# A change to a kernel

A Trainium2 kernel in Tile for eight cores. Each change is traced through the code before it is run; then its result is given, and at the end why.

## The inputs

From the reference program:

~~~python
kernel_name = 'mk_adaln_d1_jaxref_r2_8eb56f'
_drawn_inputs = setup_float32
def setup_float32(seed: int=0):
    np.random.seed(seed)
    _w = jnp.asarray
    def _L0_attn_setup():
        import jax, jax.numpy as jnp
        import numpy as np
        DIM = 512
        EPS = 1e-12
        def _rmsnorm(x, gamma):
            norm = jnp.sqrt(jnp.sum(x * x, axis=-1, keepdims=True))
            scale = jnp.asarray(np.sqrt(x.shape[-1]), x.dtype)
            return x / jnp.maximum(norm, EPS) * scale * gamma
        key = jax.random.key(0)
        k1, k2, k3 = jax.random.split(key, 3)
        b, n, d = (2, 2048, DIM)
        x = jax.random.normal(k1, (b, n, d), dtype=jnp.float32)
        w_qkva = jax.random.normal(k2, (3 * d, d), dtype=jnp.float32) * (1.0 / np.sqrt(d))
        gamma = jnp.ones((d,), dtype=jnp.float32)
        return {'x': x, 'gamma': gamma, 'w_qkva': w_qkva}
    _L0_attn_in = _L0_attn_setup()
    def _L0_ffn_setup():
        import jax, jax.numpy as jnp
        import numpy as np
        K = 2
        CAP_FACTOR = 1.25
        key = jax.random.key(0)
        ks = jax.random.split(key, 6)
        B, T, C, H, E = (8, 1024, 512, 2048, 8)
        return {'x': jax.random.normal(ks[0], (B, T, C), dtype=jnp.float32), 'Wr': jax.random.normal(ks[1], (C, E), dtype=jnp.float32) * 0.02, 'W1': jax.random.normal(ks[2], (E, C, H), dtype=jnp.float32) * 0.02, 'b1': jax.random.normal(ks[3], (E, H), dtype=jnp.float32) * 0.02, 'W2': jax.random.normal(ks[4], (E, H, C), dtype=jnp.float32) * 0.02, 'b2': jax.random.normal(ks[5], (E, C), dtype=jnp.float32) * 0.02}
    _L0_ffn_in = _L0_ffn_setup()
    _L0_c = _w((lambda *s: np.random.randn(*s).astype(np.float32) * 0.05)(4, 512))
    _L0_wmod = _w((lambda *s: np.random.randn(*s).astype(np.float32) * 0.05)(512, 6 * 512) * 512 ** (-0.5))
    _d = {'L0_attn_x': _L0_attn_in['x'], 'L0_attn_gamma': _L0_attn_in['gamma'], 'L0_attn_w_qkva': _L0_attn_in['w_qkva'], 'L0_ffn_Wr': _L0_ffn_in['Wr'], 'L0_ffn_W1': _L0_ffn_in['W1'], 'L0_ffn_b1': _L0_ffn_in['b1'], 'L0_ffn_W2': _L0_ffn_in['W2'], 'L0_ffn_b2': _L0_ffn_in['b2'], 'L0_c': _L0_c, 'L0_wmod': _L0_wmod}
    _x0 = _d['L0_attn_x']
    _d['L0_attn_x'] = jax.random.normal(jax.random.fold_in(jax.random.key(0), 1), (4, 2048, 512), dtype=_x0.dtype)
    del _x0
    return _d
def setup_float32(seed=0):
    import zlib
    import numpy as np
    out = dict(_drawn_inputs(seed))
    spreads = {'L0_attn_gamma': (1.0, 0.2)}
    factors = {'L0_ffn_Wr': 4.154,
     'L0_ffn_W1': 4.39,
     'L0_ffn_b1': 8.0,
     'L0_ffn_W2': 3.63,
     'L0_ffn_b2': 26.619}
    for name, (base, spread) in spreads.items():
        noise = np.random.default_rng([zlib.crc32(name.encode()), seed]).standard_normal(out[name].shape)
        drawn = base * np.exp(spread * noise) if base else spread * noise
        out[name] = jnp.asarray(drawn.astype(out[name].dtype))
    for name, factor in factors.items():
        out[name] = (out[name] * factor).astype(out[name].dtype)
    return out
def setup_inputs():
    return {k: jnp.asarray(v).astype(jnp.bfloat16) for k, v in setup_float32(0).items()}
~~~

## The kernel

This version passes the check below. Parts that the changes do not touch are left out, as marked.

~~~python
import numpy as np
import concourse.bass as bass
from concourse import mybir
F32 = mybir.dt.float32
F16 = mybir.dt.float16
BF16 = mybir.dt.bfloat16
I32 = mybir.dt.int32
ACT = mybir.ActivationFunctionType
ALU = mybir.AluOpType
AX = mybir.AxisListType
NB, T, D, E, H, CAP = 4, 2048, 512, 8, 2048, 320
NC = 8
TL = T // NC
SP = 107
NS = 3 * SP
ALL = ("core_a", "core_b", "hbm")
def input_shard_spec():
    return {
        "L0_attn_x": (None, ALL, None),
        "L0_ffn_W1": (ALL, None, None),
        "L0_ffn_b1": (ALL, None),
        "L0_ffn_W2": (ALL, None, None),
        "L0_ffn_b2": (ALL, None),
    }
def _tables():
    p = np.arange(128)
    t = np.arange(TL)
    f16, f32 = np.float16, np.float32
    r = np.arange(8)
    h128 = np.zeros((128, 128 + 2 * TL), f16)
    h128[:, 0:128] = np.eye(128)
    for j in range(2):
        h128[:, 128 + j * TL : 128 + (j + 1) * TL] = 2 * p[:, None] + j <= t[None, :]
    f128 = np.zeros((128, 128 + 8 + 8 + 3), f32)
    f128[:, 0:128] = np.eye(128)
    f128[:, 128:136] = r * NS - 1.0
    f128[:, 136:144] = -1e-6 * r
    f128[:SP, 144:147] = 3 * np.arange(SP)[:, None] + np.arange(3)[None, :]
    f8 = np.broadcast_to((3 * np.arange(SP)[None, :] + np.arange(3)[:, None]).reshape(1, NS), (8, NS)).astype(f32).copy()
    h8 = np.zeros((8, 17), f16)
    h8[:, 0:8] = r[:, None] < r[None, :]
    h8[:, 8:16] = r[:, None] <= r[None, :]
    h8[:, 16] = 256.0 * r
    core = np.zeros((8, 128, 104), f32)
    for c in range(8):
        m = np.zeros((8, 8), f32)
        m[:, 0:4] = ((r > 0) & (r < c))[:, None]
        m[:, 4:8] = (r < c)[:, None]
        n = np.zeros((4, 8), f32)
        n[:] = (r > 0) & (r >= c)
        core[c, :, 0:64] = m.reshape(64)
        core[c, :, 64:96] = n.reshape(32)
        core[c, :, 96:104] = r < c
    return dict(h128=h128, f128=f128, f8=f8, h8=h8, core=core)
def kernel(tc, ins, outs):
    nc = tc.nc
    V, S, G, PE = nc.vector, nc.scalar, nc.gpsimd, nc.tensor
    out = outs[0]
    x_in, gamma, wqkva = ins["L0_attn_x"], ins["L0_attn_gamma"], ins["L0_attn_w_qkva"]
    wr_in, w1_in, b1_in = ins["L0_ffn_Wr"], ins["L0_ffn_W1"], ins["L0_ffn_b1"]
    w2_in, b2_in, c_in, wmod_in = ins["L0_ffn_W2"], ins["L0_ffn_b2"], ins["L0_c"], ins["L0_wmod"]
    tb = {k: nc.inline_tensor(v, name="tbl_" + k) for k, v in _tables().items()}
    Xd = [nc.dram_tensor(f"xd{b}", [8, 128, 1024], F16) for b in range(NB)]
    Yd = [nc.dram_tensor(f"yd{b}", [8, SP, 3 * D], BF16) for b in range(NB)]
    Od = [nc.dram_tensor(f"od{b}", [8, 128, 1024], BF16) for b in range(NB)]
# ... lines 66 to 69 left out
    ):
        ev = [K.tile([8, 8, 128], F32, name=f"ev{b}") for b in range(NB)]
        incs = [K.tile([8, TL], F16, name=f"inc{b}") for b in range(NB)]
        tots = [K.tile([8, 8], F32, name=f"tots{b}") for b in range(NB)]
        shared = [z[:] for z in ev + incs + tots] + [z[:] for z in Xd + Yd + Od]
        pid = nc.sync.partition_id()
        xt = [K.tile([128, 2, D], BF16, name=f"x{b}") for b in range(NB)]
        def load(name, shape, dt, src, **kw):
            t_ = K.tile(shape, dt, name=name, **kw)
            nc.sync.dma_start(out=t_[:], in_=src)
            return t_
        def loadx(b):
            nc.sync.dma_start(out=xt[b][:], in_=x_in[b].rearrange("(p j) d -> p j d", j=2))
        wraw = K.tile([128, 12, D], BF16, name="wraw", tag="w2")
        wqv = wqkva.rearrange("(m p) d -> p m d", p=128)
        def loadw(g):
            nc.sync.dma_start(out=wraw[:, 4 * g : 4 * g + 4, :], in_=wqv[:, 4 * g : 4 * g + 4, :])
        loadx(0)
        crow = load("crow", [4, D], BF16, c_in[:, :])
        h128 = load("h128", [128, 128 + 2 * TL], F16, tb["h128"][:, :])
        gT0 = load("gT0", [128, 4], BF16, gamma.rearrange("(k p) -> p k", p=128))
        wmv = wmod_in.rearrange("(k p) n -> p k n", p=128)
        wma = K.tile([128, 4, 1024], BF16, name="wma", tag="h1")
        nc.sync.dma_start(out=wma[:], in_=wmv[:, :, 0:1024])
        loadw(2)
        loadw(1)
# ... lines 96 to 98 left out
        wmb = K.tile([128, 4, 2048], BF16, name="wmb", tag="w1")
        nc.sync.dma_start(out=wmb[:], in_=wmv[:, :, 1024:3072])
        coret = K.tile([128, 104], F32, name="coret")
        nc.sync.dma_start(out=coret[:], in_=tb["core"][bass.ds(pid, 1), :, :].rearrange("o p f -> (o p) f"))
        loadx(2)
        wr0 = load("wr0", [128, 4, 8], BF16, wr_in.rearrange("(k p) e -> p k e", p=128))
        f8 = load("f8", [8, NS], F32, tb["f8"][:, :])
        h8 = load("h8", [8, 17], F16, tb["h8"][:, :])
        b1T0 = load("b1T0", [128, 16], BF16, b1_in[0].rearrange("(k p) -> p k", p=128))
        b2T0 = load("b2T0", [128, 4], BF16, b2_in[0].rearrange("(k p) -> p k", p=128))
        loadx(3)
        id16, U = h128[:, 0:128], h128[:, 128:].rearrange("p (j t) -> p j t", j=2)
        ident, rowadd, tie, slotv = f128[:, 0:128], f128[:, 128:136], f128[:, 136:144], f128[0:SP, 144:147]
        cM = coret[:, 0:64].rearrange("p (r i) -> p r i", r=8)
        cN = coret[:, 64:96].rearrange("p (i r) -> p i r", i=4)
        cB = coret[:, 96:104]
        ones32 = K.tile([128, 128], F32, name="ones32")
        zeros = K.tile([128, TL], F32, name="zeros")
        mhalf = K.tile([128, 2], F32, name="mhalf")
        idb = K.tile([128, 128], BF16, name="idb")
        gT = K.tile([128, 4], F32, name="gT")
# ... lines 120 to 122 left out
        scT = K.tile([128, 4, 4], F16, name="scT")
        scB = K.tile([128, 4, 4, 128], F16, name="scB")
        modT = K.tile([128, 24, 4], F32, name="modT")
        Abc = K.tile([128, NB, D], F16, name="Abc")
        Sbc = K.tile([128, NB, D], F16, name="Sbc")
        wT = K.tile([128, 4, 3 * D], F16, name="wT")
        gaT = K.tile([128, 4, 4], F32, name="gaT")
        gbT = K.tile([128, 4, 4], F32, name="gbT")
        gbb = K.tile([128, 4, 4], F32, name="gbb")
        A2s = K.tile([128, 4, 4], F32, name="A2s")
        b1T = K.tile([128, 16], F32, name="b1T")
        b2T = K.tile([128, 4], F32, name="b2T")
        wrf = K.tile([128, 4, NB, 8], F32, name="wrf")
        wx = K.tile([128, 4, NB, 2, 8], F16, name="wx")
        wg = K.tile([128, 4, NB, 2, 8], F16, name="wg")
        wsum = K.tile([128, NB, 8], F32, name="wsum")
        cst = K.tile([128, NB, 8], F32, name="cst")
        x1 = [K.tile([128, 2, D], F32, name=f"x1_{b}") for b in range(NB)]
        st = [dict() for _ in range(NB)]
        def silu_c():
            sig = K.tile([4, D], F32, name="sigc")
            S.activation(sig[:], crow[:], ACT.Sigmoid)
            V.tensor_copy(idb[:], id16)
            sc = K.tile([4, D], F16, name="sc")
            V.tensor_tensor(sc[:], crow[:], sig[:], ALU.mult)
            pt = P.tile([128, 4, 4], F16, name="tpc", tag="sm")
            for k in range(4):
                PE.transpose(pt[:, k, :], sc[:, k * 128 : (k + 1) * 128], id16[0:4, 0:4])
            V.tensor_copy(scT[:], pt[:])
            V.tensor_copy(scB[:], scT[:].unsqueeze(3).to_broadcast([128, 4, 4, 128]))
            V.tensor_copy(gT[:], gT0[:])
        def modbc(b):
            for n in range(2):
                pm = P.tile([128, D], F32, name="pmb", tag="mm", bufs=4)
                for k in range(4):
                    PE.matmul(pm[:], scB[:, k, b, :], wma[:, k, n * D : (n + 1) * D], start=k == 0, stop=k == 3)
                if n == 0:
                    S.copy(Sbc[:, b, :], pm[:])
                else:
                    S.activation(Abc[:, b, :], pm[:], ACT.Identity, bias=ones32[:, 0:1])
        def w_transposes(g):
            for h in range(2):
                pw = P.tile([128, 2, 4, 128], BF16, name="pw", tag="tp")
                for i in range(2):
                    k = 2 * h + i
                    for m in range(4):
                        PE.transpose(pw[:, i, m, :], wraw[:, 4 * g + m, k * 128 : (k + 1) * 128], idb[:])
                for i in range(2):
                    k = 2 * h + i
                    dst, src = wT[:, k, g * D : (g + 1) * D], pw[:, i].rearrange("p m c -> p (m c)")
                    if i:
                        S.activation(dst, src, ACT.Copy, scale=gT[:, k : k + 1])
                    else:
                        V.tensor_scalar(dst, src, gT[:, k : k + 1], None, ALU.mult)
        def mod2():
            pm = P.tile([128, 16, 4], F32, name="pm", tag="sm")
            for m in range(16):
                for k in range(4):
                    PE.matmul(pm[:, m, :], wmb[:, k, m * 128 : (m + 1) * 128], scT[:, k, :], start=k == 0, stop=k == 3)
            S.copy(modT[:, 8:24, :], pm[:])
            yield
            for dst, lo in ((gaT, 8), (gbT, 20)):
                sgn = W.tile([128, 4, 4], F32, name="sgn")
                V.tensor_scalar(sgn[:], modT[:, lo : lo + 4, :], 0.0, 2.0, ALU.is_ge, ALU.mult)
                mag = W.tile([128, 4, 4], F32, name="mag")
                V.scalar_tensor_tensor(mag[:], modT[:, lo : lo + 4, :], -1.0, modT[:, lo : lo + 4, :], ALU.mult, ALU.max)
                V.tensor_scalar(mag[:], mag[:], 0.25, None, ALU.max)
                V.scalar_tensor_tensor(dst[:], sgn[:], -1.0, mag[:], ALU.add, ALU.mult)
            V.tensor_scalar(A2s[:], modT[:, 16:20, :], 1.0, None, ALU.add)
            wr32 = K.tile([128, 4, 8], F32, name="wr32")
            V.tensor_copy(wr32[:], wr0[:])
            bc = [128, 4, NB, 8]
            wrb = wr32[:].unsqueeze(2).to_broadcast(bc)
            V.tensor_tensor(wrf[:], wrb, A2s[:].unsqueeze(3).to_broadcast(bc), ALU.mult)
            V.tensor_copy(wx[:, :, :, 0, :], wrf[:])
            V.tensor_tensor(wx[:, :, :, 1, :], wrf[:], wx[:, :, :, 0, :], ALU.subtract)
            wgf = K.tile(bc, F32, name="wgf")
            V.tensor_tensor(wgf[:], wrf[:], gaT[:].unsqueeze(3).to_broadcast(bc), ALU.mult)
            V.tensor_copy(wg[:, :, :, 0, :], wgf[:])
            V.tensor_tensor(wg[:, :, :, 1, :], wgf[:], wg[:, :, :, 0, :], ALU.subtract)
            wsb = K.tile(bc, F32, name="wsb")
            V.tensor_tensor(wsb[:], wrb, modT[:, 12:16, :].unsqueeze(3).to_broadcast(bc), ALU.mult)
            yield
            pc = P.tile([128, 2, NB, 8], F32, name="pc", tag="sm")
            for n, src in enumerate((wrf, wsb)):
                for k in range(4):
                    PE.matmul(pc[:, n], ones32[:], src[:, k], start=k == 0, stop=k == 3)
            V.tensor_copy(wsum[:], pc[:, 0])
            V.tensor_tensor(cst[:], pc[:, 1], tie.unsqueeze(1).to_broadcast([128, NB, 8]), ALU.add)
            V.tensor_copy(b1T[:], b1T0[:])
            V.tensor_copy(b2T[:], b2T0[:])
            V.tensor_tensor(gbb[:], gbT[:], b2T[:].unsqueeze(2).to_broadcast([128, 4, 4]), ALU.mult)
        def s1(b):
            src = xt[b]
            bs = W.tile([128, 2, 6], F32, name="bs")
            mv = W.tile([128, 2, 2], F32, name="mv")
            for j in range(2):
                V.bn_stats(bs[:, j, :], src[:, j, :])
            for j in range(2):
                V.bn_aggr(mv[:, j, :], bs[:, j, :])
            ve = W.tile([128, 2], F32, name="ve")
            V.tensor_scalar(ve[:], mv[:, :, 1], 1e-5, None, ALU.add)
            rs = W.tile([128, 2], F32, name="rs")
            G.tensor_tensor(rs[:], ve[:], mhalf[:], ALU.pow)
            yield
            nm = W.tile([128, 2], F32, name="nm")
            V.scalar_tensor_tensor(nm[:], mv[:, :, 0], -1.0, rs[:], ALU.mult, ALU.mult)
            h = W.tile([128, 2, D], F16, name="h")
            for j in range(2):
                V.tensor_scalar(h[:, j, :], src[:, j, :], rs[:, j : j + 1], nm[:, j : j + 1], ALU.mult, ALU.add)
            sq = W.tile([128, D], BF16, name="sq", bufs=1)
            n2 = W.tile([128, 2], F32, name="n2")
            for j in range(2):
                V.tensor_tensor(h[:, j, :], h[:, j, :], Abc[:, b, :], ALU.mult)
                V.tensor_tensor(h[:, j, :], h[:, j, :], Sbc[:, b, :], ALU.add)
                S.activation(sq[:], h[:, j, :], ACT.Square, accum_out=n2[:, j : j + 1])
            yield
            nx = W.tile([128, 2], F32, name="nx")
            V.tensor_scalar(nx[:], n2[:], 1e-24, None, ALU.max)
            rn = W.tile([128, 2], F32, name="rn")
            G.tensor_tensor(rn[:], nx[:], mhalf[:], ALU.pow)
            yield
            tp = P.tile([128, 4, 2, 128], F16, name="tp1", tag="tp")
            for j in range(2):
                V.tensor_scalar(h[:, j, :], h[:, j, :], rn[:, j : j + 1], float(np.sqrt(512.0)), ALU.mult, ALU.mult)
                for k in range(4):
                    PE.transpose(tp[:, k, j, :], h[:, j, k * 128 : (k + 1) * 128], id16)
            hn = W.tile([128, 4, TL], F16, name="hn")
            S.copy(hn[:].rearrange("q k (p j) -> q k j p", j=2), tp[:])
            st[b]["hn"] = hn
            yield
        def s1x(b):
            tp = P.tile([128, 4, 2, 128], BF16, name="tpx", tag="tp")
            for j in range(2):
                for k in range(4):
                    PE.transpose(tp[:, k, j, :], xt[b][:, j, k * 128 : (k + 1) * 128], idb[:])
            xT = W.tile([128, 4, 2, 128], BF16, name="xT")
            S.copy(xT[:], tp[:])
            st[b]["xT"] = xT
        def s2(b):
            hn = st[b]["hn"]
            a = W.tile([128, 4, TL], F32, name="a", bufs=1)
            loc = W.tile([128, 4, TL], F16, name="loc")
            pr = W.tile([128, 4, TL], F16, name="pr")
            q = W.tile([128, 4, TL], F16, name="q")
            def mm(dst, m):
                for k in range(4):
                    PE.matmul(dst, wT[:, k, m * 128 : (m + 1) * 128], hn[:, k, :], start=k == 0, stop=k == 3)
            for k in range(4):
                pm = P.tile([128, 2, TL], F32, name="pak", tag="mm", bufs=4)
# ... lines 273 to 278 left out
            for h in range(2):
                pm = P.tile([128, 2, TL], F32, name="pq", tag="mm", bufs=4)
# ... lines 281 to 283 left out
            mk = W.tile([128, 8], F32, name="mk")
            V.tensor_copy(mk[:, 0:4], pr[:, :, TL - 1])
            V.tensor_copy(mk[:, 4:8], loc[:, :, TL - 1])
            pk = P.tile([8, 128], F32, name="pk", tag="sm")
            PE.transpose(pk[:], mk[:], ident)
            msg = W.tile([8, 128], F32, name="msg")
            V.tensor_copy(msg[:], pk[:])
            send(b, 0, ev[b][:], msg[:], repeat="R i c -> S i R c")
            yield
            ql = W.tile([128, 4, TL], F16, name="ql")
            qp = W.tile([128, 4, TL], F16, name="qp")
# ... lines 295 to 298 left out
        def s3(b):
# ... lines 300 to 302 left out
            dga = W.tile([128, 4, 128], F16, name="dga")
            for k in range(4):
                V.tensor_scalar(dga[:, k, :], id16, gaT[:, k, b : b + 1], None, ALU.mult)
            pl = P.tile([128, 2, 16], F32, name="pl", tag="sm")
            px = []
            for j in range(2):
                p_ = P.tile([128, D], F32, name="px", tag="mm", bufs=4)
# ... lines 310 to 315 left out
            ct = P.tile([128, 8, 8], F32, name="ct", tag="sm")
            for r in range(8):
                PE.transpose(ct[:, r, :], ev[b][:, r, :], ident[0:8, 0:8])
            cm = W.tile([128, 8, 8], F32, name="cm")
            V.tensor_tensor(cm[:].rearrange("p i r -> p r i"), ct[:], cM, ALU.mult)
            V.tensor_tensor(cm[:, 0:4], cm[:, 0:4], cN, ALU.add)
            sc9 = W.tile([128, 4, 8], F32, name="sc9")
# ... lines 323 to 325 left out
            gc = W.tile([128, 4], F32, name="gc")
            V.tensor_tensor(gc[:], sc9[:, :, 7], gaT[:, :, b], ALU.mult)
            dgc = W.tile([128, 4, 128], F16, name="dgc")
            for k in range(4):
                V.tensor_scalar(dgc[:, k, :], id16, gc[:, k : k + 1], None, ALU.mult)
            wc = W.tile([128, 4, 8], F16, name="wc")
# ... lines 332 to 343 left out
            bs = W.tile([128, 2, 6], F32, name="bs")
            mv = W.tile([128, 2, 2], F32, name="mv")
# ... lines 346 to 349 left out
            ve = W.tile([128, 2], F32, name="ve")
            V.tensor_scalar(ve[:], mv[:, :, 1], 1e-5, None, ALU.add)
            rs = W.tile([128, 2], F32, name="rs")
            G.tensor_tensor(rs[:], ve[:], mhalf[:], ALU.pow)
            nm = W.tile([128, 2], F32, name="nm")
            V.tensor_scalar(nm[:], mv[:, :, 0], -1.0, None, ALU.mult)
            lr = W.tile([128, 2, 8], F32, name="lr")
# ... lines 357 to 360 left out
            nmr = W.tile([128, 2], F32, name="nmr")
            V.tensor_tensor(nmr[:], nm[:], rs[:], ALU.mult)
            xr = W.tile([128, 2, D], F16, name="xr")
            for j in range(2):
                S.activation(xr[:, j, :], px[j][:], ACT.Identity, bias=nmr[:, j : j + 1], scale=rs[:, j : j + 1])
            l = W.tile([128, 2, 8], F32, name="l")
            for j in range(2):
                V.scalar_tensor_tensor(l[:, j, :], lr[:, j, :], rs[:, j : j + 1], cst[:, b, :], ALU.mult, ALU.add)
            mx = W.tile([128, 2, 8], F32, name="mx")
# ... lines 370 to 373 left out
            sel = K.tile([128, 2, 8], F16, name=f"sel{b}")
            V.tensor_tensor(sel[:], l[:], m2, ALU.is_ge)
            yield
            pi = P.tile([8, TL], F32, name="pi", tag="sm")
            for j in range(2):
                PE.matmul(pi[:], sel[:, j, :], U[:, j, :], start=j == 0, stop=j == 1)
            it = W.tile([8, TL], F16, name="it")
            V.tensor_copy(it[:], pi[:])
            tl = W.tile([8, 1], F32, name="tl")
# ... lines 383 to 389 left out
            oh1 = K.tile([128, 2, 8], F32, name=f"oh1_{b}")
            V.tensor_tensor(oh1[:], l[:], m1, ALU.is_equal)
            d = W.tile([128, 2, 8], F32, name="d")
            V.tensor_tensor(d[:], l[:], m1, ALU.subtract)
            s_ = W.tile([128, 2, 8], F32, name="s_")
            S.activation(s_[:], d[:], ACT.Sigmoid)
            om = W.tile([128, 2, 8], F32, name="om")
            V.tensor_scalar(om[:], s_[:], -1.0, 1.0, ALU.mult, ALU.add)
            V.reciprocal(om[:], om[:])
            ex = W.tile([128, 2, 8], F32, name="ex")
            V.tensor_tensor(ex[:], s_[:], om[:], ALU.mult)
            z = W.tile([128, 2], F32, name="z")
            V.tensor_reduce(z[:], ex[:], AX.X, ALU.add)
            V.reciprocal(z[:], z[:])
            pe_ = K.tile([128, 2, 8], F32, name=f"prob{b}")
# ... lines 405 to 407 left out
        def s4(b):
            inc = incs[b]
            recv(b, 1, inc[:])
            po = P.tile([8, 2], F32, name="po", tag="sm")
            for i in range(2):
                PE.matmul(po[:, i : i + 1], h8[:, 8 * i : 8 * i + 8], inc[:, TL - 1 : TL], start=True, stop=True)
            of = W.tile([8, 2], F32, name="of")
            V.tensor_copy(of[:], po[:])
            g1 = W.tile([8, NS], F32, name="g1", bufs=1)
            V.tensor_scalar(g1[:], f8[:], of[:, 1:2], None, ALU.is_ge)
            oh = W.tile([8, 3, SP], F16, name="ohr")
            V.scalar_tensor_tensor(oh[:].rearrange("p s q -> p (s q)"), f8[:], of[:, 0:1], g1[:], ALU.is_ge, ALU.subtract)
            rh = W.tile([8, 2], F16, name="rh")
# ... lines 421 to 423 left out
            pa = P.tile([SP, 3, 2], F32, name="pa", tag="sm")
            for s in range(3):
                PE.matmul(pa[:, s, :], oh[:, s, :], rh[:], start=True, stop=True)
            thr = W.tile([SP, 3], F32, name="thr")
            V.tensor_tensor(thr[:], slotv, pa[:, :, 0], ALU.subtract)
            bas = W.tile([SP, 3], F32, name="bas")
            V.tensor_copy(bas[:], pa[:, :, 1])
            cnt = W.tile([SP, 3], F32, name="cnt")
            jk = W.tile([SP, TL], BF16, name="jk", bufs=1)
            pb = P.tile([SP, 3, TL], F32, name="pb", tag="mm2", bufs=1) if False else None
            for s in range(3):
                pb = P.tile([SP, TL], F32, name="pb", tag="tp")
                PE.matmul(pb[:], oh[:, s, :], inc[:], start=True, stop=True)
                V.tensor_scalar(jk[:], pb[:], thr[:, s : s + 1], 0.0, ALU.is_le, ALU.add, accum_out=cnt[:, s : s + 1])
            tk = W.tile([SP, 3], F32, name="tk")
            V.tensor_tensor(tk[:], cnt[:], bas[:], ALU.add)
            ix = W.tile([SP, 3], I32, name="ix")
            V.tensor_scalar(ix[:], tk[:], float(T - 1), None, ALU.min)
            recv(b, 3, Xd[b][:])
            xg = W.tile([SP, 3, D], F16, name="xg")
# ... lines 444 to 448 left out
        def s4b(b):
            xg = st[b]["xg"]
            hT = W.tile([128, 4, NS], BF16, name="hT")
            for h in range(2):
                tp = P.tile([128, 2, 324], F16, name="tp3", tag="tp")
# ... lines 454 to 469 left out
        def s5(b):
            hT = st[b]["hT"]
            h1 = K.tile([128, 16, NS], BF16, name="h1", tag="h1")
            for m in range(16):
                ph = P.tile([128, NS], F32, name="ph", tag="mm", bufs=4)
# ... lines 475 to 478 left out
            yT = W.tile([128, 4, NS], BF16, name="yT", bufs=1)
            for c in range(4):
                py = P.tile([128, NS], F32, name="py", tag="mm", bufs=4)
# ... lines 482 to 488 left out
        def s5b(b):
            yT = st[b]["yT"]
            ys = W.tile([SP, 3, D], BF16, name="ys")
            for s in range(3):
                tp = P.tile([SP, 4, 128], BF16, name="tp4", tag="tp")
                for c in range(4):
                    PE.transpose(tp[:, c, :], yT[:, c, s * SP : (s + 1) * SP], idb[:])
                (V.tensor_copy if s == 1 else S.copy)(ys[:, s, :], tp[:].rearrange("p c d -> p (c d)"))
            send(b, 4, Yd[b][:], ys[:].rearrange("p s d -> p (s d)"), repeat="R p f -> S R p f")
            yield
        def s6(b):
            recv(b, 2, tots[b][:])
            om_ = W.tile([8, 8], F32, name="offm")
            V.tensor_tensor(om_[:], tots[b][:], cB[0:8, :], ALU.mult)
            o1 = W.tile([8, 1], F32, name="o1")
            V.tensor_reduce(o1[:], om_[:], AX.X, ALU.add)
            dg8 = W.tile([8, 8], F32, name="dg8")
            V.tensor_scalar(dg8[:], ident[0:8, 0:8], o1[:], None, ALU.mult)
            yield
            pp = P.tile([128, 2, 8], F32, name="pp", tag="sm")
            sel, oh1, prob = st[b]["sel"], st[b]["oh1"], st[b]["prob"]
            for j in range(2):
                for i in range(2):
                    PE.matmul(pp[:, j, :], U[:, i, :].rearrange("q (p j) -> q j p", j=2)[:, j, :], sel[:, i, :], start=i == 0, stop=False)
                PE.matmul(pp[:, j, :], ones32[0:8, :], dg8[:], start=False, stop=True)
            yield
            ke = W.tile([128, 2, 8], F32, name="ke")
            V.tensor_scalar(ke[:], pp[:], float(CAP), None, ALU.is_le)
            ro = W.tile([128, 2, 8], F32, name="ro")
            V.tensor_tensor(ro[:], pp[:], rowadd.unsqueeze(1).to_broadcast([128, 2, 8]), ALU.add)
            mk = W.tile([128, 2, 2, 8], F32, name="mk2")
            V.tensor_tensor(mk[:, 0], oh1[:], ke[:], ALU.mult)
            V.tensor_tensor(mk[:, 1], sel[:], ke[:], ALU.mult)
            V.tensor_tensor(mk[:, 1], mk[:, 1], mk[:, 0], ALU.subtract)
            tmp = W.tile([128, 2, 2, 8], F32, name="tmp2")
            V.tensor_tensor(tmp[:], mk[:], ro[:].unsqueeze(1).to_broadcast([128, 2, 2, 8]), ALU.mult)
            fi = W.tile([128, 2, 2], F32, name="fi")
            V.tensor_reduce(fi[:], tmp[:], AX.X, ALU.add)
            ci = K.tile([128, 2, 2], I32, name=f"ci{b}")
            V.tensor_copy(ci[:], fi[:])
            tmp3 = W.tile([128, 2, 2, 8], F32, name="tmp3")
            V.tensor_tensor(tmp3[:], mk[:], prob[:].unsqueeze(1).to_broadcast([128, 2, 2, 8]), ALU.mult)
            wt = K.tile([128, 2, 2], F32, name=f"wt{b}")
            V.tensor_reduce(wt[:], tmp3[:], AX.X, ALU.add)
            st[b].update(ci=ci, wt=wt)
            yield
        def s7(b):
# ... lines 536 to 538 left out
            ob = W.tile([128, 2, D], BF16, name="ob")
            ygs = []
            for j in range(2):
                yg = W.tile([128, 2, D], BF16, name="yg", tag="yg", bufs=2)
                ygs.append(yg)
                for i in range(2):
                    G.indirect_dma_start(yg[:, i, :], None, yrows, bass.IndirectOffsetOnAxis(ap=ci[:, i, j : j + 1], axis=0))
            yield
            for j in range(2):
                yg = ygs[j]
                V.scalar_tensor_tensor(x1[b][:, j, :], yg[:, 0, :], wt[:, 0, j : j + 1], x1[b][:, j, :], ALU.mult, ALU.add)
                V.scalar_tensor_tensor(ob[:, j, :], yg[:, 1, :], wt[:, 1, j : j + 1], x1[b][:, j, :], ALU.mult, ALU.add)
            send(b, 5, Od[b][:], ob[:].rearrange("p j d -> p (j d)"), repeat="R p f -> S R p f")
            yield
        def s8(b):
            recv(b, 5, Od[b][:])
            nc.sync.dma_start(out=out[b].rearrange("(r p j) d -> r p (j d)", r=8, j=2), in_=Od[b][:])
            yield
# ... lines 557 to 559 left out
        ):
            incv = {}
            def send(b, i, dst, src, **kw):
                incv[b, i] = cc.remote_dma_broadcast_einops(dst, src, remote_sem=cc.sems[6 * b + i], **kw)
            def recv(b, i, dst):
                cc.wait_inc(cc.sems[6 * b + i], incv[b, i], acquire=[dst])
            gens = {}
            fns = dict(s1=s1, s2=s2, s3=s3, s4=s4, s4b=s4b, s5=s5, s5b=s5b, s6=s6, s7=s7, s8=s8)
            def adv(name, n=1):
                if name not in gens:
                    f, b = name.split(".")
                    gens[name] = fns[f](int(b))
                for _ in range(n):
                    if next(gens[name], 1) == 1:
                        return False
                return True
            def full(name):
                while adv(name):
                    pass
            def seq(*items):
                for it in items:
                    if isinstance(it, tuple):
                        adv(*it)
                    elif callable(it):
                        it()
                    else:
                        full(it)
            m2 = mod2()
            adv("s1.0")
            silu_c()
            modbc(0)
            w_transposes(2)
            adv("s1.0")
            w_transposes(1)
            adv("s1.0")
            adv("s1.0")
            w_transposes(0)
            adv("s2.0", 2)
            modbc(1)
            adv("s1.1")
            adv("s2.0", 2)
            s1x(0)
            adv("s1.1")
            adv("s2.0")
            next(m2)
            adv("s1.1")
            adv("s2.0")
            next(m2)
            for _ in m2:
                pass
            w1 = load("w1", [128, 4, H], BF16, w1_in[0].rearrange("(k p) h -> p k h", p=128), tag="w1")
            w2 = load("w2", [128, 16, D], BF16, w2_in[0].rearrange("(k p) c -> p k c", p=128), tag="w2")
            adv("s3.0")
            adv("s1.1")
            modbc(2)
            adv("s3.0")
            adv("s2.1")
            adv("s3.0")
            adv("s2.1")
            adv("s3.0")
            adv("s2.1", 2)
            s1x(1)
            adv("s3.0")
            adv("s1.2")
            adv("s2.1")
            modbc(3)
            adv("s1.2")
            adv("s4.0")
            adv("s2.1")
            adv("s3.1")
            adv("s1.2")
            adv("s4.0")
            adv("s1.2")
            adv("s3.1")
            adv("s2.2")
            adv("s3.1")
            adv("s2.2")
            adv("s3.1")
            adv("s2.2")
            adv("s4b.0")
            def weave(main, start, per, aux):
                n = 0
                aux = list(aux)
                while True:
                    alive = adv(main)
                    n += 1
                    if n >= start and (n - start) % per == 0 and aux:
                        seq((aux.pop(0),))
                    if not alive:
                        break
                for a_ in aux:
                    seq((a_,))
            x_2, x_3 = "s1x.2", "s1x.3"
            fns["s1x"] = lambda b: iter([s1x(b)])
            weave("s5.0", 1, 2, ["s3.1", "s2.2", x_2, "s1.3", "s2.2", "s1.3", "s2.2", "s4.1", "s3.2", "s4.1", "s1.3", "s1.3", "s3.2", "s2.3", "s4b.1", "s2.3"])
            full("s5b.0")
            weave("s5.1", 0, 2, ["s3.2", "s2.3", "s3.2", "s2.3", "s3.2", x_3, "s2.3", "s2.3", "s4.2", "s3.3", "s6.0", "s3.3", "s4.2", "s3.3", "s6.0", "s6.0", "s4b.2"])
            full("s5b.1")
            weave("s5.2", 0, 3, ["s3.3", "s7.0", "s3.3", "s6.1", "s7.0", "s4.3", "s6.1", "s6.1", "s4.3", "s8.0", "s4b.3"])
            full("s5b.2")
            weave("s5.3", 0, 4, ["s6.2", "s6.2", "s6.2", "s7.1", "s7.1", "s6.3", "s6.3", "s6.3", "s8.1"])
            full("s5b.3")
            for nm_ in ["s7.2", "s7.3", "s8.2", "s8.3"]:
                full(nm_)
~~~

## The check

Each version is built for the chip and then run in the instruction-level simulator with its race detector on. The run must end, and the outputs must be finite and agree with the reference within bounds. A version can fail by a data race, a semaphore race, a deadlock, NaN or inf, wrong values, a read of memory that it has not written, or a refusal by the build. The simulator fills memory that was never written with NaN and refuses most reads of bytes that still belong to an earlier tile. Tile gives a tile its slot at its first write; tiles of one tag take their slots in the order in which the code first writes them, while other ready work may be reordered; a deadlock over slots is found when the kernel is built.

## Change 1, to the kernel above

~~~diff
--- before.py
+++ after.py
@@ -1,6 +1,8 @@
 import numpy as np
 import concourse.bass as bass
 from concourse import mybir
+from concourse.libnrt import PhysicalAddress, logical_to_physical_core_id
+from concourse.replica_groups import get_dma_mask_from_physical
 F32 = mybir.dt.float32
 F16 = mybir.dt.float16
 BF16 = mybir.dt.bfloat16
@@ -62,16 +64,16 @@
     tb = {k: nc.inline_tensor(v, name="tbl_" + k) for k, v in _tables().items()}
     Xd = [nc.dram_tensor(f"xd{b}", [8, 128, 1024], F16) for b in range(NB)]
     Yd = [nc.dram_tensor(f"yd{b}", [8, SP, 3 * D], BF16) for b in range(NB)]
-    Od = [nc.dram_tensor(f"od{b}", [8, 128, 1024], BF16) for b in range(NB)]
     with (
         tc.sbuf_pool(name="const", bufs=1) as K,
         tc.sbuf_pool(name="work", bufs=2) as W,
         tc.psum_pool(name="psum", bufs=2) as P,
     ):
-        ev = [K.tile([8, 8, 128], F32, name=f"ev{b}") for b in range(NB)]
+        ev = [K.tile([64, 128], F32, name=f"ev{b}") for b in range(NB)]
         incs = [K.tile([8, TL], F16, name=f"inc{b}") for b in range(NB)]
         tots = [K.tile([8, 8], F32, name=f"tots{b}") for b in range(NB)]
-        shared = [z[:] for z in ev + incs + tots] + [z[:] for z in Xd + Yd + Od]
+        Ob = [K.tile([128, 7, 1024], BF16, name=f"Ob{i}") for i in range(2)]
+        shared = [z[:] for z in ev + incs + tots + Ob] + [z[:] for z in Xd + Yd]
         pid = nc.sync.partition_id()
         xt = [K.tile([128, 2, D], BF16, name=f"x{b}") for b in range(NB)]
         def load(name, shape, dt, src, **kw):
@@ -84,30 +86,31 @@
         wqv = wqkva.rearrange("(m p) d -> p m d", p=128)
         def loadw(g):
             nc.sync.dma_start(out=wraw[:, 4 * g : 4 * g + 4, :], in_=wqv[:, 4 * g : 4 * g + 4, :])
-        loadx(0)
         crow = load("crow", [4, D], BF16, c_in[:, :])
-        h128 = load("h128", [128, 128 + 2 * TL], F16, tb["h128"][:, :])
-        gT0 = load("gT0", [128, 4], BF16, gamma.rearrange("(k p) -> p k", p=128))
+        id16t = load("id16", [128, 128], F16, tb["h128"][:, 0:128])
         wmv = wmod_in.rearrange("(k p) n -> p k n", p=128)
         wma = K.tile([128, 4, 1024], BF16, name="wma", tag="h1")
         nc.sync.dma_start(out=wma[:], in_=wmv[:, :, 0:1024])
+        loadx(0)
         loadw(2)
+        gT0 = load("gT0", [128, 4], BF16, gamma.rearrange("(k p) -> p k", p=128))
         loadw(1)
         loadw(0)
         loadx(1)
         f128 = load("f128", [128, 147], F32, tb["f128"][:, :])
         wmb = K.tile([128, 4, 2048], BF16, name="wmb", tag="w1")
         nc.sync.dma_start(out=wmb[:], in_=wmv[:, :, 1024:3072])
+        wr0 = load("wr0", [128, 4, 8], BF16, wr_in.rearrange("(k p) e -> p k e", p=128))
         coret = K.tile([128, 104], F32, name="coret")
         nc.sync.dma_start(out=coret[:], in_=tb["core"][bass.ds(pid, 1), :, :].rearrange("o p f -> (o p) f"))
         loadx(2)
-        wr0 = load("wr0", [128, 4, 8], BF16, wr_in.rearrange("(k p) e -> p k e", p=128))
+        Ut = load("U", [128, 2 * TL], F16, tb["h128"][:, 128:])
         f8 = load("f8", [8, NS], F32, tb["f8"][:, :])
         h8 = load("h8", [8, 17], F16, tb["h8"][:, :])
         b1T0 = load("b1T0", [128, 16], BF16, b1_in[0].rearrange("(k p) -> p k", p=128))
         b2T0 = load("b2T0", [128, 4], BF16, b2_in[0].rearrange("(k p) -> p k", p=128))
         loadx(3)
-        id16, U = h128[:, 0:128], h128[:, 128:].rearrange("p (j t) -> p j t", j=2)
+        id16, U = id16t[:], Ut[:].rearrange("p (j t) -> p j t", j=2)
         ident, rowadd, tie, slotv = f128[:, 0:128], f128[:, 128:136], f128[:, 136:144], f128[0:SP, 144:147]
         cM = coret[:, 0:64].rearrange("p (r i) -> p r i", r=8)
         cN = coret[:, 64:96].rearrange("p (i r) -> p i r", i=4)
@@ -120,11 +123,13 @@
         G.memset(mhalf[:], -0.5)
         G.memset(ones32[:], 1.0)
         G.memset(zeros[:], 0.0)
+        dz = K.tile([128, 512], BF16, name="dz", tag="dz")
+        V.memset(dz[:], 0.0)
         scT = K.tile([128, 4, 4], F16, name="scT")
         scB = K.tile([128, 4, 4, 128], F16, name="scB")
         modT = K.tile([128, 24, 4], F32, name="modT")
-        Abc = K.tile([128, NB, D], F16, name="Abc")
-        Sbc = K.tile([128, NB, D], F16, name="Sbc")
+        Abc = K.tile([128, NB, D], F16, name="Abc", tag="Abc")
+        Sbc = K.tile([128, NB, D], F16, name="Sbc", tag="Sbc")
         wT = K.tile([128, 4, 3 * D], F16, name="wT")
         gaT = K.tile([128, 4, 4], F32, name="gaT")
         gbT = K.tile([128, 4, 4], F32, name="gbT")
@@ -137,8 +142,12 @@
         wg = K.tile([128, 4, NB, 2, 8], F16, name="wg")
         wsum = K.tile([128, NB, 8], F32, name="wsum")
         cst = K.tile([128, NB, 8], F32, name="cst")
-        x1 = [K.tile([128, 2, D], F32, name=f"x1_{b}") for b in range(NB)]
+        x1 = [K.tile([128, 2, D], F16, name=f"x1_{b}") for b in range(NB)]
         st = [dict() for _ in range(NB)]
+        def warm(n):
+            pz = P.tile([128, 512], F32, name="pz", tag="mm", bufs=4)
+            for _ in range(n):
+                PE.matmul(pz[:], dz[:, 0:128], dz[:], start=True, stop=True)
         def silu_c():
             sig = K.tile([4, D], F32, name="sigc")
             S.activation(sig[:], crow[:], ACT.Sigmoid)
@@ -181,18 +190,15 @@
                     PE.matmul(pm[:, m, :], wmb[:, k, m * 128 : (m + 1) * 128], scT[:, k, :], start=k == 0, stop=k == 3)
             S.copy(modT[:, 8:24, :], pm[:])
             yield
-            for dst, lo in ((gaT, 8), (gbT, 20)):
-                sgn = W.tile([128, 4, 4], F32, name="sgn")
-                V.tensor_scalar(sgn[:], modT[:, lo : lo + 4, :], 0.0, 2.0, ALU.is_ge, ALU.mult)
-                mag = W.tile([128, 4, 4], F32, name="mag")
-                V.scalar_tensor_tensor(mag[:], modT[:, lo : lo + 4, :], -1.0, modT[:, lo : lo + 4, :], ALU.mult, ALU.max)
-                V.tensor_scalar(mag[:], mag[:], 0.25, None, ALU.max)
-                V.scalar_tensor_tensor(dst[:], sgn[:], -1.0, mag[:], ALU.add, ALU.mult)
+            sgn = W.tile([128, 4, 4], F32, name="sgn")
+            V.tensor_scalar(sgn[:], modT[:, 8:12, :], 0.0, 2.0, ALU.is_ge, ALU.mult)
+            mag = W.tile([128, 4, 4], F32, name="mag")
+            V.scalar_tensor_tensor(mag[:], modT[:, 8:12, :], -1.0, modT[:, 8:12, :], ALU.mult, ALU.max)
+            V.tensor_scalar(mag[:], mag[:], 0.25, None, ALU.max)
+            V.scalar_tensor_tensor(gaT[:], sgn[:], -1.0, mag[:], ALU.add, ALU.mult)
             V.tensor_scalar(A2s[:], modT[:, 16:20, :], 1.0, None, ALU.add)
-            wr32 = K.tile([128, 4, 8], F32, name="wr32")
-            V.tensor_copy(wr32[:], wr0[:])
             bc = [128, 4, NB, 8]
-            wrb = wr32[:].unsqueeze(2).to_broadcast(bc)
+            wrb = wr0[:].unsqueeze(2).to_broadcast(bc)
             V.tensor_tensor(wrf[:], wrb, A2s[:].unsqueeze(3).to_broadcast(bc), ALU.mult)
             V.tensor_copy(wx[:, :, :, 0, :], wrf[:])
             V.tensor_tensor(wx[:, :, :, 1, :], wrf[:], wx[:, :, :, 0, :], ALU.subtract)
@@ -201,17 +207,24 @@
             V.tensor_copy(wg[:, :, :, 0, :], wgf[:])
             V.tensor_tensor(wg[:, :, :, 1, :], wgf[:], wg[:, :, :, 0, :], ALU.subtract)
             wsb = K.tile(bc, F32, name="wsb")
-            V.tensor_tensor(wsb[:], wrb, modT[:, 12:16, :].unsqueeze(3).to_broadcast(bc), ALU.mult)
+            G.tensor_tensor(wsb[:], wrb, modT[:, 12:16, :].unsqueeze(3).to_broadcast(bc), ALU.mult)
+            sgb = W.tile([128, 4, 4], F32, name="sgb")
+            G.tensor_scalar(sgb[:], modT[:, 20:24, :], 0.0, 2.0, ALU.is_ge, ALU.mult)
+            G.tensor_scalar(sgb[:], sgb[:], -1.0, None, ALU.add)
+            mgb = W.tile([128, 4, 4], F32, name="mgb")
+            G.tensor_tensor(mgb[:], sgb[:], modT[:, 20:24, :], ALU.mult)
+            G.tensor_scalar(mgb[:], mgb[:], 0.25, None, ALU.max)
+            G.tensor_tensor(gbT[:], sgb[:], mgb[:], ALU.mult)
+            G.tensor_copy(b1T[:], b1T0[:])
+            G.tensor_copy(b2T[:], b2T0[:])
+            G.tensor_tensor(gbb[:], gbT[:], b2T[:].unsqueeze(2).to_broadcast([128, 4, 4]), ALU.mult)
             yield
             pc = P.tile([128, 2, NB, 8], F32, name="pc", tag="sm")
             for n, src in enumerate((wrf, wsb)):
                 for k in range(4):
                     PE.matmul(pc[:, n], ones32[:], src[:, k], start=k == 0, stop=k == 3)
-            V.tensor_copy(wsum[:], pc[:, 0])
+            S.copy(wsum[:], pc[:, 0])
             V.tensor_tensor(cst[:], pc[:, 1], tie.unsqueeze(1).to_broadcast([128, NB, 8]), ALU.add)
-            V.tensor_copy(b1T[:], b1T0[:])
-            V.tensor_copy(b2T[:], b2T0[:])
-            V.tensor_tensor(gbb[:], gbT[:], b2T[:].unsqueeze(2).to_broadcast([128, 4, 4]), ALU.mult)
         def s1(b):
             src = xt[b]
             bs = W.tile([128, 2, 6], F32, name="bs")
@@ -281,6 +294,7 @@
                 mm(pm[:, 0, :], 2 * h)
                 mm(pm[:, 1, :], 2 * h + 1)
                 S.copy(q[:, 2 * h : 2 * h + 2, :], pm[:])
+            yield
             mk = W.tile([128, 8], F32, name="mk")
             V.tensor_copy(mk[:, 0:4], pr[:, :, TL - 1])
             V.tensor_copy(mk[:, 4:8], loc[:, :, TL - 1])
@@ -288,7 +302,7 @@
             PE.transpose(pk[:], mk[:], ident)
             msg = W.tile([8, 128], F32, name="msg")
             V.tensor_copy(msg[:], pk[:])
-            send(b, 0, ev[b][:], msg[:], repeat="R i c -> S i R c")
+            send(b, 0, ev[b][:], msg[:], repeat="R i c -> S (R i) c")
             yield
             ql = W.tile([128, 4, TL], F16, name="ql")
             qp = W.tile([128, 4, TL], F16, name="qp")
@@ -314,8 +328,7 @@
             yield
             recv(b, 0, ev[b][:])
             ct = P.tile([128, 8, 8], F32, name="ct", tag="sm")
-            for r in range(8):
-                PE.transpose(ct[:, r, :], ev[b][:, r, :], ident[0:8, 0:8])
+            PE.transpose(ct[:].rearrange("p r i -> p (r i)"), ev[b][:], ident[0:64, 0:64])
             cm = W.tile([128, 8, 8], F32, name="cm")
             V.tensor_tensor(cm[:].rearrange("p i r -> p r i"), ct[:], cM, ALU.mult)
             V.tensor_tensor(cm[:, 0:4], cm[:, 0:4], cN, ALU.add)
@@ -358,6 +371,7 @@
             V.tensor_tensor(lr[:], pl[:, :, 0:8], lr[:], ALU.add)
             for j in range(2):
                 V.scalar_tensor_tensor(lr[:, j, :], wsum[:, b, :], nm[:, j : j + 1], lr[:, j, :], ALU.mult, ALU.add)
+            yield
             nmr = W.tile([128, 2], F32, name="nmr")
             V.tensor_tensor(nmr[:], nm[:], rs[:], ALU.mult)
             xr = W.tile([128, 2, D], F16, name="xr")
@@ -495,6 +509,9 @@
                     PE.transpose(tp[:, c, :], yT[:, c, s * SP : (s + 1) * SP], idb[:])
                 (V.tensor_copy if s == 1 else S.copy)(ys[:, s, :], tp[:].rearrange("p c d -> p (c d)"))
             send(b, 4, Yd[b][:], ys[:].rearrange("p s d -> p (s d)"), repeat="R p f -> S R p f")
+            if b >= 2:
+                dep = mybir.DependencyInfo(mybir.DependencyClass.Sync, mybir.DependencyReason.DATA)
+                tc.add_manual_dep(cc.last_trigger.ins, st[b - 2]["od"].ins.name, dep, reason="out buffer free")
             yield
         def s6(b):
             recv(b, 2, tots[b][:])
@@ -536,23 +553,34 @@
             ci, wt = st[b]["ci"], st[b]["wt"]
             recv(b, 4, Yd[b][:])
             yrows = Yd[b][:].rearrange("r p (s d) -> (r p s) d", s=3)
-            ob = W.tile([128, 2, D], BF16, name="ob")
-            ygs = []
-            for j in range(2):
-                yg = W.tile([128, 2, D], BF16, name="yg", tag="yg", bufs=2)
-                ygs.append(yg)
+            ob = K.tile([128, 2, D], BF16, name="ob", tag="Sbc")
+            yg = K.tile([128, 2, 2, D], BF16, name="yg", tag="Abc")
+            for j in range(2):
                 for i in range(2):
-                    G.indirect_dma_start(yg[:, i, :], None, yrows, bass.IndirectOffsetOnAxis(ap=ci[:, i, j : j + 1], axis=0))
-            yield
-            for j in range(2):
-                yg = ygs[j]
-                V.scalar_tensor_tensor(x1[b][:, j, :], yg[:, 0, :], wt[:, 0, j : j + 1], x1[b][:, j, :], ALU.mult, ALU.add)
-                V.scalar_tensor_tensor(ob[:, j, :], yg[:, 1, :], wt[:, 1, j : j + 1], x1[b][:, j, :], ALU.mult, ALU.add)
-            send(b, 5, Od[b][:], ob[:].rearrange("p j d -> p (j d)"), repeat="R p f -> S R p f")
-            yield
+                    G.indirect_dma_start(yg[:, j, i, :], None, yrows, bass.IndirectOffsetOnAxis(ap=ci[:, i, j : j + 1], axis=0))
+            yield
+            for j in range(2):
+                V.scalar_tensor_tensor(x1[b][:, j, :], yg[:, j, 0, :], wt[:, 0, j : j + 1], x1[b][:, j, :], ALU.mult, ALU.add)
+                V.scalar_tensor_tensor(ob[:, j, :], yg[:, j, 1, :], wt[:, 1, j : j + 1], x1[b][:, j, :], ALU.mult, ALU.add)
+            flat = ob[:].rearrange("p j d -> p (j d)")
+            ow = Ob[b % 2]
+            nc.sync.dma_start(out=out[b, 0:TL].rearrange("(p j) d -> p (j d)", j=2), in_=flat)
+            sem = cc.sems[6 * b + 5]
+            for arm in tc.SwitchCoreId([mybir.EngineType.Pool], n=128):
+                r = arm.logical % 8
+                if r:
+                    to = peer(arm, 0)
+                    cc.remote_dma(ow[:, r - 1, :], flat, remote_sem=sem, pid=to.pnc, routing_id=to.rid, dma_engine_mask=get_dma_mask_from_physical(arm.pa.phys, to.phys))
+                else:
+                    n = sum(get_dma_mask_from_physical(peer(arm, q).phys, arm.pa.phys).bit_count() for q in range(1, 8))
+                    cc.wait_inc(sem, n, acquire=[ow[:]])
+            yield
+        def peer(arm, r):
+            log = arm.logical - arm.logical % 8 + r
+            return PhysicalAddress.from_phys(logical_to_physical_core_id(log, arm.node_id_4), node_id=arm.node_id_4)
         def s8(b):
-            recv(b, 5, Od[b][:])
-            nc.sync.dma_start(out=out[b].rearrange("(r p j) d -> r p (j d)", r=8, j=2), in_=Od[b][:])
+            od = nc.sync.dma_start(out=out[b, TL:].rearrange("(r p j) d -> p r (j d)", r=7, j=2), in_=Ob[b % 2][:])
+            st[b]["od"] = od
             yield
         with (
             tc.collective(replica_groups=[list(range(8))], shared_outs=shared, sems=6 * NB) as cc,
@@ -585,79 +613,46 @@
                     else:
                         full(it)
             m2 = mod2()
+            fns["s1x"] = lambda b: iter([s1x(b)])
+            fns["m2"] = lambda b: m2
+            fns["mb"] = lambda b: iter([modbc(b)])
+            warm(12)
+            silu_c()
+            G.memset(Ob[0][:], 0.0)
+            G.memset(Ob[1][:], 0.0)
             adv("s1.0")
-            silu_c()
             modbc(0)
+            adv("s1.0")
             w_transposes(2)
             adv("s1.0")
+            adv("s1.0")
             w_transposes(1)
-            adv("s1.0")
-            adv("s1.0")
+            seq("s1x.0", ("s2.0", 4))
             w_transposes(0)
-            adv("s2.0", 2)
-            modbc(1)
-            adv("s1.1")
-            adv("s2.0", 2)
-            s1x(0)
-            adv("s1.1")
-            adv("s2.0")
-            next(m2)
-            adv("s1.1")
-            adv("s2.0")
-            next(m2)
-            for _ in m2:
-                pass
+            for it in ["s2.0", "s1.1", "s2.0", "m2.0", "s2.0", "mb.1", "m2.0", "m2.0", "s3.0", "s1.1"]:
+                adv(it)
             w1 = load("w1", [128, 4, H], BF16, w1_in[0].rearrange("(k p) h -> p k h", p=128), tag="w1")
             w2 = load("w2", [128, 16, D], BF16, w2_in[0].rearrange("(k p) c -> p k c", p=128), tag="w2")
-            adv("s3.0")
-            adv("s1.1")
-            modbc(2)
-            adv("s3.0")
-            adv("s2.1")
-            adv("s3.0")
-            adv("s2.1")
-            adv("s3.0")
-            adv("s2.1", 2)
-            s1x(1)
-            adv("s3.0")
-            adv("s1.2")
-            adv("s2.1")
-            modbc(3)
-            adv("s1.2")
-            adv("s4.0")
-            adv("s2.1")
-            adv("s3.1")
-            adv("s1.2")
-            adv("s4.0")
-            adv("s1.2")
-            adv("s3.1")
-            adv("s2.2")
-            adv("s3.1")
-            adv("s2.2")
-            adv("s3.1")
-            adv("s2.2")
-            adv("s4b.0")
-            def weave(main, start, per, aux):
-                n = 0
-                aux = list(aux)
-                while True:
-                    alive = adv(main)
-                    n += 1
-                    if n >= start and (n - start) % per == 0 and aux:
-                        seq((aux.pop(0),))
-                    if not alive:
-                        break
-                for a_ in aux:
-                    seq((a_,))
-            x_2, x_3 = "s1x.2", "s1x.3"
-            fns["s1x"] = lambda b: iter([s1x(b)])
-            weave("s5.0", 1, 2, ["s3.1", "s2.2", x_2, "s1.3", "s2.2", "s1.3", "s2.2", "s4.1", "s3.2", "s4.1", "s1.3", "s1.3", "s3.2", "s2.3", "s4b.1", "s2.3"])
-            full("s5b.0")
-            weave("s5.1", 0, 2, ["s3.2", "s2.3", "s3.2", "s2.3", "s3.2", x_3, "s2.3", "s2.3", "s4.2", "s3.3", "s6.0", "s3.3", "s4.2", "s3.3", "s6.0", "s6.0", "s4b.2"])
-            full("s5b.1")
-            weave("s5.2", 0, 3, ["s3.3", "s7.0", "s3.3", "s6.1", "s7.0", "s4.3", "s6.1", "s6.1", "s4.3", "s8.0", "s4b.3"])
-            full("s5b.2")
-            weave("s5.3", 0, 4, ["s6.2", "s6.2", "s6.2", "s7.1", "s7.1", "s6.3", "s6.3", "s6.3", "s8.1"])
-            full("s5b.3")
-            for nm_ in ["s7.2", "s7.3", "s8.2", "s8.3"]:
-                full(nm_)
+            def run(txt):
+                for it in txt.split():
+                    adv(it)
+            run("s3.0 s1.1 s1.1 s3.0 s2.1 s3.0 s2.1 s3.0 s2.1 s2.1 s2.1 mb.2 s1x.1 s1.2 s2.1 s2.1 s3.0 s1.2")
+            run("s4.0 s3.1 mb.3 s1.2 s4.0 s1.2 s3.1 s2.2 s3.1 s2.2 s3.1 s2.2 s3.1 s2.2 s4b.0")
+            def weave(main, n, txt):
+                aux = txt.split()
+                at = [round(i * n / len(aux)) for i in range(len(aux))]
+                step = 0
+                while adv(main):
+                    step += 1
+                    while at and at[0] <= step:
+                        at.pop(0)
+                        adv(aux.pop(0))
+                for it in aux:
+                    adv(it)
+            weave("s5.0", 31, "s2.2 s1x.2 s2.2 s1.3 s2.2 s3.1 s1.3 s4.1 s1.3 s3.2 s4.1 s1.3 s3.2 s2.3 s3.2 s2.3 s3.2 s2.3 s3.2 s2.3 s4b.1")
+            weave("s5.1", 31, "s2.3 s5b.0 s1x.3 s2.3 s2.3 s3.2 s6.0 s6.0 s6.0 s3.3 s4.2 s3.3 s4.2 s3.3 s3.3 s7.0 s3.3 s3.3 s4b.2 s7.0")
+            weave("s5.2", 31, "s6.1 s5b.1 s8.0 s6.1 s6.1 s4.3 s4.3 s7.1 s4b.3 s7.1")
+            weave("s5.3", 31, "s6.2 s5b.2 s8.1 s6.2 s6.2 s6.3 s6.3 s6.3 s7.2 s7.2")
+            run("s5b.3 s8.2 s7.3 s7.3 s8.3")
+            for name in list(gens):
+                assert not adv(name), name
~~~

### Trace

1. Hunks in order.
 - Imports for physical addresses and DMA masks.
 - `Od` (DRAM) is dropped; `ev` becomes [64,128]; `Ob`, two SBUF tiles [128,7,1024] BF16, joins `shared`.
 - Loads are reordered; `h128` splits into `id16t` and `Ut`.
 - New `dz`; `Abc` and `Sbc` get tags; `x1` becomes F16; `warm` uses PSUM tag `mm`.
 - `mod2` moves gate and bias work to GpSimd; `wr32` is gone; `wsum` is copied by ScalarE.
 - `s2` gains a yield before `mk`; the `ev` send uses `(R i) c`; `s3` makes one transpose and gains a yield before `nmr`.
 - `s5b` gains a manual dependency for b>=2.
 - `s7` puts `ob`/`yg` in tags `Sbc`/`Abc`, writes its own rows to `out`, sends to core 0, and waits on `sems[6*b+5]` there only.
 - `s8` writes rows TL onward from `Ob`.
 - The schedule is rewritten, with a closing assert.

2. Space, per partition. `Ob` adds 2 x 14336 = 28672 bytes and `dz` 1024. `ev` drops from 4096 to 512 four times (-14336), `x1` from 4096 to 2048 four times (-8192), and `ob` and `yg` leave the work pool (-4096 each). The sum is -1024 before small tiles; no growth of note.

3. Does the new `ev` layout feed the same columns? Rank R writes partitions 8R..8R+7. The transpose of [64,128] with `ident[0:64, 0:64]` gives [128,64], column 8R+i. Before, `ct[:, r, :]` held i of rank r: the same element. 64 fp32 columns are 256 bytes, one bank, fp32 in and out. Equal.

4. Loads and names. `id16` is read by `silu_c`, `tp1` and `dga`, and `id16t` is loaded before all of these. `U` is first read in `s3`, after the load of `Ut`. `wrb` now reads BF16 `wr0` directly, with the same values. `dz` is set by `V.memset` before `warm(12)`; `pz` is [128,512] F32, one bank, every matmul has start and stop, and nobody reads it, so its slot is freed after the last matmul.

5. `mod2` on GpSimd. All operands (`modT`, `wr0`, `b1T0`, `b2T0`) lie in SBUF, so the PSUM ban is not met. `sgb` = 2*(x>=0)-1, `mgb` = max(sgb*x, 0.25), `gbT` is their product: the old formula. The operations are elementwise on the same partitions, so the Trainium skill's GPSIMD warning about reading another Q7 core's partitions does not bite. `pc` is now read by ScalarE and VectorE from one bank; the Trainium skill's PSUM page makes that a collision if simultaneous, but Tile serializes two engines on one bank of a tensor.

6. Do the generators finish, given `assert not adv(name)`?
 - `s1` has 4 yields: s1.0 four calls, s1.1 two plus two, s1.2 two plus two, s1.3 four.
 - `s2` had 6 advances and now needs 7: s2.0 4+3; s2.1 seven; s2.2 4+3; s2.3 4+3.
 - `s3` goes from 5 to 6: s3.0 1+5; s3.1 5+1; s3.2 5+1; s3.3 six.
 - `s4` two each, `s6` three each, `s7` two each, `s8`, `s5b` and `s4b` one each. `m2` is called three times for two yields. `s5` is drained by `weave`.
 The assert holds on the printed lines; `s4b` is partly left out, with the same single call as before.

7. Are producers ahead? `mb.1` precedes the second s1.1, `mb.2` the second s1.2, and `mb.3` all of s1.3. `s1x.b` precedes `s3.b` for each b. `m2` ends before s3.0 and before `w1` takes the slot of `wmb`. `s5b.0` comes at step 2 of s5.1, before that generator's `yT` in its c loop.

8. Can PSUM slots lock? `px` holds two of four `mm` slots across the new yield. s3.1 starts after s3.0's sixth call, s3.2 after s3.1's, s3.3 after s3.2's, so two pairs never coexist; `pak`, `pq` and `pm` turn over on the remaining two. In `sm`, `pl` is read before the new yield, and `pp` is held across one yield of `s6`. s6.0 runs as three calls in a row between s3.2's end and s3.3's start; the later `s6` run with no `s3` alive. No cycle.

9. Tags `Abc` and `Sbc`. Their last readers are in s1.3's second stage, weave 1; the first `yg` write is s7.0 in weave 2. `yg` needs 2*2*512*2 = 4096 bytes, exactly `Abc`'s size. `ob` for b=1 must wait for the local DMA and the remote read of `ob` for b=0; both are traced accessors of the tile, so its release depends on them.

10. Is `Ob` safe across cores? Remote writes of b=0 meet core 0's `G.memset(Ob[0][:], 0.0)`. That memset is traced before `G.tensor_tensor(rs[:], ...)` of s1.0. If it completes first in GpSimd's FIFO, VectorE's wait on `rs` also covers it; every later send of core 0, `Yd[0]` included, descends from that, and core r writes only after `recv(b, 4, ...)`. Could the scheduler move the memset behind? It has no inputs and comes earlier, and dozens of later GpSimd operations before `Yd[0]` give the same chain. Closed by `recv(b, 4, Yd[b][:])`.

11. Reuse for b=2 of `Ob[0]`: core 0's `od` of b=0 must have read it. s8.0 is in weave 3 and s5b.2 in weave 4, so `st[0]["od"]` exists; `add_manual_dep` puts core 0's `Yd[2]` trigger behind that DMA with class Sync, and every core waits for all eight `Yd[2]` parts before s7.2 sends. b=3 is likewise: s8.1 precedes s5b.3.

12. Semaphore counts. The sender's mask is from (own, core 0), the receiver's sum from (peer q, own) for q = 1..7: the same seven pairs. Each semaphore index 6b+5 is used once, below 24. Core 0's GpSimd stalls in s7.0 until the others reach the same point; these need only sends core 0 placed earlier. No cycle.

13. Rows: core r fills slot r-1, and `out[b, TL:]` with r=7 puts slot r-1 at rows 256r onward. On other cores the tail of `out` is zeros from the memset, finite. Does the check read those copies? The printed lines do not say; the deliberate zero fill fits an output taken from core 0. This remains the open risk for values. F16 `x1` rounds finely beside the BF16 output.

14. Weighing: no fault followed from a printed line. The riskiest access is the remote write into core 0's `Ob[b % 2]`, closed by the dependency on `st[b - 2]["od"]` together with `recv(b, 4, ...)`. The forecast is a pass, with wrong values through the outputs of cores 1 to 7 as the main alternative.

Verdict before the run: it passes the check (chance of passing: 74 in 100).

### Result

The version passed the check.

## Why change 1 passed

A near version deadlocked:

~~~text
concourse.bass_interp.DeadlockException: Deadlock detected!
Tile h1_1090 (needed by I-1096, InstActivation from kernel.py::491) is waiting for a slot of tag 'h1' (without tag= or offset=, a tile's tag is its name) of pool 'const' (bufs=1); all of that tag's slots are held by wma_127.
Tile ph_1134 (needed by I-1135, InstMatmult from kernel.py::490) is waiting for a slot of tag 'mm' of pool 'psum' (bufs=4); all of that tag's slots are held by ph_1091, ph_1128, pq_1097, pq_1107.
If the tiles on a line above must be live at the same time, raise bufs= for their tag or give some of them another tag.
[cut]
~~~

From that version to this one (the hunks that bear on the fault; 8 others are left out):

~~~diff
--- before.py
+++ after.py
@@ -636,5 +638,5 @@
                     adv(it)
             run("s3.0 s1.1 s1.1 s3.0 s2.1 s3.0 s2.1 s3.0 s2.1 s2.1 s2.1 mb.2 s1x.1 s1.2 s2.1 s2.1 s3.0 s1.2")
-            run("s4.0 s3.1 s1.2 s4.0 s1.2 s3.1 s2.2 s3.1 s2.2 s3.1 s2.2 s3.1 s2.2 s4b.0")
+            run("s4.0 s3.1 mb.3 s1.2 s4.0 s1.2 s3.1 s2.2 s3.1 s2.2 s3.1 s2.2 s3.1 s2.2 s4b.0")
             def weave(main, n, txt):
                 aux = txt.split()
@@ -648,5 +650,5 @@
                 for it in aux:
                     adv(it)
-            weave("s5.0", 31, "s2.2 s1x.2 s2.2 mb.3 s1.3 s2.2 s3.1 s1.3 s4.1 s1.3 s3.2 s4.1 s1.3 s3.2 s2.3 s3.2 s2.3 s3.2 s2.3 s3.2 s2.3 s4b.1")
+            weave("s5.0", 31, "s2.2 s1x.2 s2.2 s1.3 s2.2 s3.1 s1.3 s4.1 s1.3 s3.2 s4.1 s1.3 s3.2 s2.3 s3.2 s2.3 s3.2 s2.3 s3.2 s2.3 s4b.1")
             weave("s5.1", 31, "s2.3 s5b.0 s1x.3 s2.3 s2.3 s3.2 s6.0 s6.0 s6.0 s3.3 s4.2 s3.3 s4.2 s3.3 s3.3 s7.0 s3.3 s3.3 s4b.2 s7.0")
             weave("s5.2", 31, "s6.1 s5b.1 s8.0 s6.1 s6.1 s4.3 s4.3 s7.1 s4b.3 s7.1")
~~~

The easiest place to break is the slot of tag `h1`. `wma` (`name="wma", tag="h1"`, pool `const` with `bufs=1`) and the FFN buffer `h1` of `s5` share it, so `h1` cannot be first written until the last reader of `wma`, `modbc(3)`, has run. `modbc` itself needs slots of PSUM tag `mm` for `pmb`, and tiles of one tag are first written in code order.

The near version had `mb.3` inside `weave("s5.0", ...)`, after `s5.0` had begun. Its message gives both halves: `h1_1090`, needed by I-1096, waits for `wma_127`; `ph_1134` waits for tag `mm`, held by `ph_1091`, `ph_1128`, `pq_1097` and `pq_1107`. The `ph` tiles drain only into `h1`. The two `pq` tiles likely wait for ScalarE copies queued behind I-1096. `mb.3`, written later, cannot get a `pmb` slot, so `wma` is never released.

Here `run("s4.0 s3.1 mb.3 s1.2 ...")` finishes every use of `wma` before the first `ph`. The kernel before the change did the same, with `modbc(3)` ahead of its first `weave`. The rule comes from the check's statement on slots and from the message.

On a chip. No chip run of this version is shown, and a pass in the simulator leaves that open.

The trace in hindsight. The trace reached the pass without the decisive check: it never follows tag `h1` or the release of `wma`. Step 7 notes that `mb.3` precedes "all of s1.3", a data order only. Step 8 closes the `mm` slots by naming `pak`, `pq` and `pm`, leaving out `ph`, which with `pq` held the slots in the near version's cycle, and `pmb`, which needed one. The tile named `pm` is the one in `mod2`; its tag is `sm`, so it takes no `mm` slot.

Step 12 is false in "Core 0's GpSimd stalls in s7.0": `cc.wait_inc` by default executes nothing and holds no engine, and core 0's later accesses of `ow`, such as the read in `s8`, wait for the count.

The byte sum of -1024 and the call counts recount correctly. The call counts of `s2`, `s3`, `s4` and `s4b` rest in part on left-out lines. The result settles step 13's doubt: this check accepts the zero tails on the other cores.

To carry over. When a schedule is rewoven, list the tiles that share a one-slot tag and check that every reader of the old tile is placed before the new tile's first write, and before the tiles whose PSUM slots those readers would need.
